# A change to a kernel

A Trainium2 kernel in raw Bass. Each change is traced through the code before it is run; then its result is given, and at the end why.

## The inputs

From the reference program:

~~~python
kernel_name = 'mk_dlrm_tower_d1_rec_r8_636a32'
~~~

The reference program's inputs, by name, type and shape:

~~~text
dense_ctx: float32 [512, 16]
ids: int32 [512, 27]
tbl_0: float32 [1250, 128]
tbl_1: float32 [12500, 128]
tbl_2: float32 [125000, 128]
tbl_3: float32 [1000, 128]
tbl_4: float32 [1000, 128]
tbl_5: float32 [1250, 128]
tbl_6: float32 [1250, 128]
tbl_7: float32 [1000, 128]
tbl_8: float32 [1000, 128]
tbl_9: float32 [1250, 128]
tbl_10: float32 [1250, 128]
tbl_11: float32 [12500, 128]
tbl_12: float32 [1000, 128]
tbl_13: float32 [1000, 128]
tbl_14: float32 [12500, 128]
tbl_15: float32 [12500, 128]
tbl_16: float32 [1000, 128]
tbl_17: float32 [1250, 128]
tbl_18: float32 [1250, 128]
tbl_19: float32 [1000, 128]
tbl_20: float32 [1000, 128]
tbl_21: float32 [1250, 128]
tbl_22: float32 [12500, 128]
tbl_23: float32 [1250, 128]
tbl_24: float32 [12500, 128]
tbl_25: float32 [1250, 128]
tbl_26: float32 [1000, 128]
W_top1: float32 [367, 512]
b_top1: float32 [512]
W_top2: float32 [512, 256]
b_top2: float32 [256]
W_top3: float32 [256, 1]
~~~

## The kernel

This version passes the check below. Parts that the changes do not touch are left out, as marked.

~~~python
from contextlib import ExitStack
import concourse.bass as bass
from concourse import mybir
F32 = mybir.dt.float32
F32R = mybir.dt.float32r
I32 = mybir.dt.int32
U32 = mybir.dt.uint32
ALU = mybir.AluOpType
ACT = mybir.ActivationFunctionType
P = 128
QUAD = 32
QUADS = P // QUAD
BANK = 512
TGROUP = 4
EXACT_ROWS = 4096
ROWBUFS = 24
WARMUP = 5
WARM_AGAIN = 5
TABLEBUFS = 4
HOTBUFS = 16
HIGHS_FIRST = 4
HOTS_FIRST = 2
BOTH_FIRST = 3
LOW_PIECE = 4
# ... lines 25 to 47 stand in the diff
    DROWS, B = dense.shape[1:]
    D = gathered[0].shape[1]
    H1 = w1.shape[2]
    H2 = w2.shape[2]
    OB1, OB2 = H1 // P, H2 // P
    PR = 125
# ... lines 54 to 56 left out
    FIRST = [sum(WIDTH[:p]) for p in range(NSETS)]
    PER_ROW = [picked[FIRST[p]].shape[0] // PR for p in range(NSETS)]
    HOT = [sum(PER_ROW[:p]) for p in range(NSETS + 1)]
    MOST = max(PER_ROW)
    SET_OF = [p for p in range(NSETS) for _ in range(WIDTH[p])]
    BLOCKS = P // QUADS
    REGION = 16
    REGIONS = BLOCKS // REGION
    assert D == P and B == CHUNKS * P == BANK and F <= QUAD - DROWS and OB1 == 4 and OB2 == 2
    assert HOT[WHOLE] % HOTBUFS == MOST and WHOLE % 2 == 1 and min(WIDTH[WHOLE:]) == PAIR
    assert min(PER_ROW) == MOST and MOST % LOW_PIECE == 0 and max(WIDTH) <= PAIR and HOT[NSETS] - HOT[WHOLE] == HOTBUFS == 2 * MOST and HALVED == 2
    assert all(picked[i].shape[0] == PR * PER_ROW[SET_OF[i]] <= EXACT_ROWS for i in range(K))
    LOW = low_columns(F)
    MOVED = moved_row(1, F)
# ... lines 71 to 93 stand in the diff
        def ps(name, shape):
            return ctx.enter_context(nc.psum_tensor(name, shape, F32))
        def sem(name):
            return ctx.enter_context(nc.semaphore(name))
        idx = sb("idx", [P, CHUNKS, F - K], I32)
        rows = sb("rows", [P, ROWBUFS, D])
        with ExitStack() as loading:
            ids_int = sb("ids_int", [P, B], I32, within=loading)
        embT = sb("embT", [P, B, QUAD])
        pairs = sb("pairs", [P, CHUNKS, TILES, P])
        ident = sb("ident", [P, P])
# ... lines 105 to 107 left out
        with ExitStack() as picking:
            table = sb("table", [PR, TABLEBUFS, MOST, D], within=picking)
            ids_f = sb("ids_f", [P, B], F32R, within=picking)
            chooser = sb("chooser", [P, K], F32R, within=picking)
            rownum = sb("rownum", [PR, MOST], within=picking)
            wanted = sb("wanted", [PR, 2, PAIR, B], within=picking)
            high = sb("high", [PR, 2, PAIR, MOST, D], F32R, within=picking)
            low = sb("low", [PR, 2, PAIR, MOST, D], F32R, within=picking)
            onehot = sb("onehot", [PR, HOTBUFS, PAIR, B], F32R, within=picking)
        w1_sb = sb("w1_sb", [P, TILES, H1])
        w2_sb = sb("w2_sb", [P, OB1, H2])
        stage = sb("stage", [LOW, 2, LOW, P])
        h1 = sb("h1", [P, 2, OB1, P])
        h2 = sb("h2", [P, 2, OB2, P])
        y_sb = sb("y_sb", [1, B])
        acc = ps("acc", [P, 4, BANK])
        wide = ps("wide", [P, 2, BANK])
        tp = ps("tp", [P, 2, TGROUP, P])
        s_ids = sem("s_ids")
# ... lines 127 to 129 left out
        s_w2 = sem("s_w2")
        s_small = sem("s_small")
        s_dense = sem("s_dense")
# ... lines 133 to 142 stand in the diff
        s_spreadfirst = sem("s_spreadfirst")
        s_wanted = sem("s_wanted")
        s_wantedsecond = sem("s_wantedsecond")
# ... lines 146 to 149 left out
        s_used = sem("s_used")
        s_half = sem("s_half")
        s_pickout = sem("s_pickout")
# ... lines 153 to 164 stand in the diff
        s_h2 = sem("s_h2")
        s_h2out = [sem(f"s_h2out{i}") for i in range(2)]
        s_yacc = sem("s_yacc")
        s_yout = sem("s_yout")
        def h1_order(c):
            return (0, 1, 2, 3) if c % 2 == 0 else (2, 3, 0, 1)
        def h1_bank(c, o):
            return tp[:, o, 0, :] if c == LASTC and o < 2 else acc[:, o, 0:P]
        def h2_bank(c, o):
            return h1_bank(c, h1_order(c)[o])
        def y_bank(c):
            return h2_bank(c, 0)[0:1]
        def h1_done(c, o):
            return c * OB1 + h1_order(c).index(o) + 1
        def h1_left(c, o):
            return 2 * c + h1_order(c).index(o) // 2 + 1
        def moved_count(c):
            return 16 * MOVES * (c // 2 + 1)
# ... lines 183 to 186 left out
        def products(h, columns):
            return wide[:, h, 0:REGION * columns].rearrange("p (g n) -> p g n", g=REGION)
        def sample(c, s, g):
            return c * P + s * BLOCKS + g
        def of_sample(c, s, g, a, b):
# ... lines 192 to 218 stand in the diff
            return copy(stage[:, c % 2, :, b0:b0 + REGION],
# ... lines 220 to 243 stand in the diff
        def _(sp):
            def load_table(i):
                if i >= TABLEBUFS:
                    sp.wait_ge(s_low, i - TABLEBUFS + 1)
                k = PER_ROW[SET_OF[i]]
                rows_of = picked[i].rearrange("(p k) d -> p k d", k=k)
                cut = PR // 16 * 16
                for a, b in ((0, cut), (cut, PR)):
                    sp.dma_start(table[a:b, i % TABLEBUFS, 0:k, :], rows_of[a:b]).then_inc(s_table[i % TABLEBUFS], 16)
            sp.dma_start(idx[:, :, :], ids).then_inc(s_ids, 16)
            sp.wait_ge(s_idszero, 1)
            sp.dma_start(ids_int[0:K, :], ids_picked).then_inc(s_idsp, 16)
            for i in range(K):
                load_table(i)
            sp.dma_start(w3_sb[:, :], w3).then_inc(s_small, 16)
            sp.dma_start(b1_sb[:, :], b1).then_inc(s_small, 16)
            sp.dma_start(b2_sb[:, :], b2).then_inc(s_small, 16)
            sp.wait_ge(s_cleared, 1)
            for r in range(TILES):
                sp.dma_start(pairs[P - DROWS:P, :, r, :],
                             dense[r].rearrange("d (c b) -> d c b", c=CHUNKS)).then_inc(s_dense, 16)
            sp.wait_ge(s_low, K)
            sp.dma_start(w1_sb[:, :, :], w1).then_inc(s_w1, 16)
            sp.dma_start(w2_sb[:, :, :], w2).then_inc(s_w2, 16)
            def move(c):
                for j, (first, last) in enumerate(MOVED_SETS):
                    at = QUAD * j + moved_row(j, F)
                    sp.dma_start(pairs[at:at + last, c, 0:last - first + 1, :],
                                 stage[0:last, c % 2, first - 1:last, :]).then_inc(s_moved[c % 2], 16)
# ... lines 273 to 275 left out
            for c in range(CHUNKS):
                for e in range(2):
                    if c < STAGED:
                        sp.wait_ge(s_pairs[e], REGIONS * (c + 1))
                    else:
                        sp.wait_ge(s_stage[e], c - STAGED + 1)
                        if c < LASTC:
                            sp.wait_ge(s_pairs[e], REGIONS * c + 1)
                move(c)
            for c in range(CHUNKS):
                store_y(c)
            sp.wait_ge(s_y, 16 * CHUNKS)
        @block.gpsimd
        def _(pool):
            nc.gpsimd.iota(rownum[:, :], base=0, pattern=[[1, MOST]], channel_multiplier=MOST,
                           allow_small_or_imprecise_dtypes=True).then_inc(s_rownum, 1)
            nc.gpsimd.memset(ident[:, :], 0.0).then_inc(s_zeroident, 1)
            pool.wait_ge(s_zeroident, 1)
            nc.gpsimd.affine_select(out=ident[:, :], in_=ident[:, :], compare_op=ALU.not_equal, fill=1.0,
# ... lines 295 to 301 stand in the diff
                            pool.wait_ge(s_tp, groups_before(n - ROWBUFS))
                        pool.indirect_dma_start(
# ... lines 304 to 309 stand in the diff
                if p >= 1:
                    pe.wait_ge(s_wanted, p)
                if p == 1:
                    pe.wait_ge(s_wantedsecond, 1)
                for t in range(WIDTH[p]):
                    last = nc.tensor.matmul(wide[:, t, :], chooser[:, FIRST[p] + t:FIRST[p] + t + 1].to_broadcast([P, P]), ids_f[:, :],
# ... lines 316 to 319 left out
            def pick(p):
                def times(part, t, k, start, stop):
                    return nc.tensor.matmul(acc[:, pick_bank(p, t), :], part[:, p % 2, t, k, :],
# ... lines 323 to 325 left out
                first = HIGHS_FIRST if p == 0 else 1
                for t in range(WIDTH[p]):
                    pe.wait_ge(s_high, FIRST[p] + t + 1)
                    for k in range(first):
# ... lines 330 to 340 left out
                for k in range(first, PER_ROW[p]):
# ... lines 342 to 344 left out
                    for t in range(WIDTH[p]):
                        times(high, t, k, False, False)
                        last = times(low, t, k, False, k == PER_ROW[p] - 1)
                    last.then_inc(s_used, 1)
            def pick_half(p, half, k0, k1):
                cols = slice(half * (B // 2), (half + 1) * (B // 2))
# ... lines 351 to 357 left out
                for k in range(k0, k1):
# ... lines 359 to 362 left out
                    for t in range(WIDTH[p]):
                        for part in (high, low):
                            last = nc.tensor.matmul(acc[:, pick_bank(p, t), cols], part[:, p % 2, t, k, :],
                                                    onehot[:, (HOT[p] + k) % HOTBUFS, t, cols],
                                                    start=(k == 0 and part is high),
                                                    stop=(k == PER_ROW[p] - 1 and part is low))
# ... lines 369 to 395 stand in the diff
                        pe.wait_ge(s_emb[bank], (groups + 1 - bank) // 2)
                    if n >= 2:
                        for e in range(2):
                            pe.wait_ge(s_pairs[e], n - 1)
                for g in range(part * (REGION // 2), (part + 1) * (REGION // 2)):
                    for s in range(QUADS):
                        last = nc.tensor.matmul(products(h, columns)[QUAD * s:QUAD * s + columns, g, :],
                                                of_sample(c, s, h * REGION + g, 0, columns),
# ... lines 404 to 422 stand in the diff
                                            start=(r == 0), stop=(r == TILES - 1))
                if r == TILES - 1:
                    last.then_inc(s_h1, 1)
            def bank_free(c, o):
                if c == 0:
# ... lines 428 to 435 stand in the diff
                    pe.wait_ge(s_h2out[1], c)
                else:
                    pe.wait_ge(s_h1out[o % 2], h1_left(c - 1, o))
            def layer1(c, blocks):
                pe.wait_ge(s_moved[c % 2], moved_count(c))
                if c == STAGED:
                    for e in range(2):
                        pe.wait_ge(s_pairs[e], REGIONS * (c + 1))
# ... lines 444 to 449 stand in the diff
                    i = order[n]
                    pe.wait_ge(s_h1out[i % 2], h1_left(c, i))
                    for o in range(OB2):
                        if n == 0 and o == 1:
                            pe.wait_ge(s_h1out[order[1] % 2], h1_left(c, order[1]))
# ... lines 455 to 458 left out
            def layer3(c):
                for i in range(OB2):
                    pe.wait_ge(s_h2out[i], c + 1)
                    last = nc.tensor.matmul(y_bank(c), w3_sb[:, i:i + 1], h2[:, c % 2, i, :],
                                            start=(i == 0), stop=(i == OB2 - 1))
                last.then_inc(s_yacc, 1)
            pe.wait_ge(s_ident, 1)
            for _ in range(WARMUP):
                nc.tensor.matmul(acc[:, 0, 0:P], ident[:, :], ident[:, :], start=True, stop=True)
# ... lines 468 to 470 left out
            for _ in range(WARM_AGAIN):
# ... lines 472 to 501 left out
            gram(1, 0, 0)
            pick_half(b, 1, 4, 6)
            gram(1, 0, 1)
            pick_half(b, 1, 6, MOST)
            gram(1, 1, 0)
            transposes(10)
            gram(1, 1, 1)
            pe.wait_ge(s_w1, 16)
            pe.wait_ge(s_small, 48)
            pe.wait_ge(s_dense, 16 * TILES)
            layer1(0, h1_order(0))
# ... lines 513 to 516 left out
            layer3(0)
            transposes(13)
            layer1(1, h1_order(1))
            transposes(14)
            layer2(1, (0, 1))
            gram(2, 0, 0)
            layer2(1, (2, 3))
# ... lines 524 to 559 stand in the diff
            def one_hot(p, k):
                n = HOT[p] + k
                if n >= HOTBUFS:
# ... lines 563 to 566 left out
            def both_hot(half, k, done):
                cols = slice(half * (B // 2), (half + 1) * (B // 2))
                return nc.vector.tensor_scalar(onehot[:, k:k + MOST + 1:MOST, :, cols], wanted[:, :, :, cols],
                                               rownum[:, k:k + 1], None, ALU.is_equal).then_inc(done, 1)
            def split_low(i):
# ... lines 572 to 576 left out
                for a in range(0, k, LOW_PIECE):
                    last = nc.vector.tensor_tensor(low[:, p % 2, t, a:a + LOW_PIECE, :],
                                                   table[:, i % TABLEBUFS, a:a + LOW_PIECE, :],
                                                   high[:, p % 2, t, a:a + LOW_PIECE, :].bitcast(F32), ALU.subtract)
                last.then_inc(s_low, 1)
            def transposed(n):
                dve.wait_ge(s_tp, n + 1)
                emb_out(nc.vector.tensor_copy, n).then_inc(s_emb[n % 2], 1)
            def gram_out(c, h):
                dve.wait_ge(s_gram, c * REGIONS + h + 1)
                if c >= 2 and h == 0:
                    dve.wait_ge(s_moved[c % 2], moved_count(c - 2))
                pairs_out(nc.vector.tensor_copy, c, h, (0, 1)).then_inc(s_pairs[0], 1)
# ... lines 590 to 614 stand in the diff
                        dve.wait_ge(s_h1, h1_done(c, o))
                        nc.vector.tensor_scalar(h1[:, c % 2, o, :], h1_bank(c, o), b1_sb[:, o:o + 1], 0.0,
                                                ALU.add, ALU.max).then_inc(s_h1out[0], 1)
            def h2_block(c):
                dve.wait_ge(s_h2, c * OB2 + 1)
                nc.vector.tensor_scalar(h2[:, c % 2, 0, :], h2_bank(c, 0), b2_sb[:, 0:1], 0.0,
                                        ALU.add, ALU.max).then_inc(s_h2out[0], 1)
            def y_row(c):
                dve.wait_ge(s_yacc, c + 1)
                nc.vector.tensor_copy(y_sb[0:1, c * P:(c + 1) * P], y_bank(c)).then_inc(s_yout, 1)
            nc.vector.memset(ids_int[:, :], 0).then_inc(s_idszero, 1)
            dve.wait_ge(s_ident, 1)
            nc.vector.tensor_copy(chooser[:, :], ident[:, 0:K]).then_inc(s_chooser, 1)
# ... lines 628 to 630 left out
            nc.vector.tensor_copy(wanted[:, 0, 1, :], wide[0:PR, 1, :]).then_inc(s_wantedsecond, 1)
# ... lines 632 to 648 left out
                        split_low(FIRST[WHOLE + 1] + t)
                dve.wait_ge(s_used, HOT[WHOLE - 1] + k + 1)
                both_hot(0, k, s_onehot)
# ... lines 652 to 657 stand in the diff
            dve.wait_ge(s_onehot_rest, MOST)
            gram_out(0, 0)
            transposed(9)
# ... lines 661 to 664 left out
            h1_blocks(0, h1_order(0))
            h2_block(0)
            transposed(12)
            y_row(0)
            h1_blocks(1, h1_order(1))
            transposed(14)
# ... lines 671 to 693 stand in the diff
            def split_high(i):
                p, t = SET_OF[i], i - FIRST[SET_OF[i]]
                k = PER_ROW[p]
# ... lines 697 to 699 left out
                nc.scalar.copy(high[:, p % 2, t, 0:k, :], table[:, i % TABLEBUFS, 0:k, :]).then_inc(s_high, 1)
            def wanted_out(p):
# ... lines 702 to 704 left out
                nc.scalar.copy(wanted[:, p % 2, 0:WIDTH[p], :], wide[0:PR, 0:WIDTH[p], :]).then_inc(s_wanted, 1)
            def picked_out(p):
                act.wait_ge(s_used, HOT[p + 1])
                bank = pick_bank(p, 0)
                nc.scalar.copy(embT[:, :, FIRST[p]:FIRST[p] + WIDTH[p]],
                               acc[:, bank:bank + WIDTH[p], :].rearrange("d t b -> d b t"),
                               ).then_inc(s_pickout, 1)
            def half_out(p, half):
                act.wait_ge(s_half, half_done(p, half))
                cols = slice(half * (B // 2), (half + 1) * (B // 2))
                bank = pick_bank(p, 0)
                nc.scalar.copy(embT[:, cols, FIRST[p]:FIRST[p] + WIDTH[p]],
                               acc[:, bank:bank + WIDTH[p], cols].rearrange("d t b -> d b t"),
                               ).then_inc(s_halfout, 1)
            def transposed(n):
                act.wait_ge(s_tp, n + 1)
                emb_out(nc.scalar.copy, n).then_inc(s_emb[n % 2], 1)
            def gram_out(c, h):
                act.wait_ge(s_gram, c * REGIONS + h + 1)
                if c >= 2 and h == 0:
                    act.wait_ge(s_moved[c % 2], moved_count(c - 2))
                pairs_out(nc.scalar.copy, c, h, (2, 3)).then_inc(s_pairs[1], 1)
# ... lines 727 to 749 stand in the diff
                        act.wait_ge(s_h1, h1_done(c, o))
                        nc.scalar.activation(h1[:, c % 2, o, :], h1_bank(c, o), ACT.Relu,
                                             bias=b1_sb[:, o:o + 1]).then_inc(s_h1out[1], 1)
# ... lines 753 to 757 left out
            nc.scalar.copy(wanted[:, 0, 0, :], wide[0:PR, 0, :]).then_inc(s_wanted, 1)
# ... lines 759 to 764 left out
            for p in range(WHOLE):
# ... lines 766 to 776 left out
                if p == 0:
                    nc.scalar.mul(pairs[:, :, :, :].rearrange("p c r b -> p (c r b)"),
                                  ident[:, 0:1].to_broadcast([P, CHUNKS * TILES * P]), 0.0).then_inc(s_cleared, 1)
# ... lines 780 to 792 left out
            h1_blocks(0, h1_order(0))
# ... lines 794 to 796 left out
            h1_blocks(1, h1_order(1))
            h2_block(1)
# ... lines 799 to 815 stand in the diff
    import numpy as np
    import concourse.bacc as bacc
    from concourse.bass_utils import run_bass_kernel_spmd
    ids, dense, w1 = inputs["ids"], inputs["dense_ctx"], inputs["W_top1"]
    B, F = ids.shape
    h1 = w1.shape[1]
    drows = dense.shape[1] // TILES
    order = slot_order(F)
    slot_of = {t: n for n, t in enumerate(order)}
    placed = np.zeros((QUADS, QUAD, TILES, h1), w1.dtype)
    pair = 0
    for t in range(F):
        for u in range(t + 1, F):
            lower, upper = sorted((slot_of[t], slot_of[u]))
            placed[pair_place(lower, upper, F)] = w1[pair]
# ... lines 831 to 838 stand in the diff
        "b1": inputs["b_top1"].reshape(-1, P).T,
        "w2": inputs["W_top2"].reshape(h1 // P, P, -1).transpose(1, 0, 2),
        "b2": inputs["b_top2"].reshape(-1, P).T,
        "w3": inputs["W_top3"].reshape(-1, P).T,
# ... lines 843 to 848 stand in the diff
        a = np.ascontiguousarray(a)
        arrays[f"in_{name}_dram"] = a
        ap[name] = nc.dram_tensor(f"in_{name}_dram", a.shape, mybir.dt.from_np(a.dtype), kind="ExternalInput").ap()
# ... lines 852 to 857 stand in the diff
~~~

## The check

Each version is built for the chip and then run in the instruction-level simulator with its race detector on. The run must end, and the outputs must be finite and agree with the reference within bounds. A version can fail by a data race, a semaphore race, a deadlock, NaN or inf, wrong values, a read of memory that it has not written, or a refusal by the build. The simulator fills memory that was never written with NaN and refuses most reads of bytes that still belong to an earlier tile.

## Change 1, to the kernel above

~~~diff
--- before.py
+++ after.py
@@ -25,23 +25,28 @@
 TILES = 4
 PAIR = 2
 HALVED = 2
-LATE_TILES = 2
+QUARTERS = 4
 MOVED_SETS = ((1, 4), (5, 7), (8, 10))
 SETS = ((3, 4), (7, 8), (12, 13), (16, 19), (20, 26))
 PICKED = tuple(t for tables in SETS for t in tables)
+ALONE = 2
+LOW_BANK = 1
 def low_columns(features):
     return features - 1 - QUADS * TILES
+def first_upper(j):
+    return {0: 8, 1: 0, 2: 1, 3: 9}[j]
 def pair_place(lower, upper, features):
-    low = low_columns(features)
-    if upper > low:
-        return (upper - low - 1) % QUADS, lower, (upper - low - 1) // QUADS
+    n = upper - low_columns(features) - 1
+    if n >= 0:
+        j = 1 + n % 2 if n < 8 else 3 * (n % 2)
+        return j, lower, (n - first_upper(j)) // 2
     j = [first <= upper <= last for first, last in MOVED_SETS].index(True)
     return j, moved_row(j, features) + lower, upper - MOVED_SETS[j][0]
 def moved_row(j, features):
     return features - 1 if j == 0 else features - 1 - QUADS
 def slot_order(features):
-    return list(PICKED) + [t for t in range(features) if t not in PICKED]
-def dlrm_tower(nc, ids, ids_picked, dense, picked, gathered, w1, b1, w2, b2, w3, out):
+    return list(PICKED) + [ALONE] + [t for t in range(features) if t not in PICKED and t != ALONE]
+def dlrm_tower(nc, ids, ids_picked, dense, picked, gathered, joined, w1, b1, w2, b2, w3, out):
     K = len(picked)
     F = K + len(gathered)
     CHUNKS = ids.shape[1]
@@ -71,23 +76,26 @@
     MOVES = len(MOVED_SETS)
     assert LOW == MOVED_SETS[-1][1] and CHUNKS == 4
     assert all(moved_row(j, F) + last <= QUAD for j, (first, last) in enumerate(MOVED_SETS))
-    assert all(last - first + 1 <= (TILES if j == 0 else TILES - 1) for j, (first, last) in enumerate(MOVED_SETS))
+    assert all(last - first + 1 <= TILES for first, last in MOVED_SETS)
+    assert QUADS == 4 and TILES == 4 and LOW + 8 <= MOVED and LOW + QUADS * TILES + 1 == F
     assert w1.shape[1] == TILES
-    LATE = F - QUADS * LATE_TILES
-    LATE_COLUMNS = F - LATE
     GROUP_STARTS = [K + n for n in (0, 3, 6, 9, 13, 17)]
     GROUPS = list(zip(GROUP_STARTS[:-1], GROUP_STARTS[1:]))
     NG = len(GROUPS)
-    END = CHUNKS * NG - 1
     LASTC = CHUNKS - 1
+    ALONE_GROUP = LASTC * NG
     STAGED = LASTC - 1
-    EARLY_GROUPS = LASTC * NG + sum(b <= LATE for a, b in GROUPS)
+    PART = P // QUARTERS
+    STRIP = PART // QUADS
+    PARTS = F - K - 1
+    WHOLES = QUARTERS // 2
     HALF = TGROUP // 2
-    assert REGION * (LATE - 1) <= BANK
     WHILE_PICKING = (1, 3, 5, 6, 7)
     assert NG == 5 and LOW <= K and max(b - a for a, b in GROUPS) <= TGROUP and NSETS == 5
-    assert GROUP_STARTS[NG] == F and LATE in GROUP_STARTS and GROUP_STARTS[NG - 1] == F - TGROUP
-    assert BLOCKS * LATE_COLUMNS <= BANK
+    assert GROUP_STARTS[NG] == F and PARTS == TGROUP * len(joined) and QUARTERS == len(joined) == TGROUP == P // QUAD
+    assert (CHUNKS * (F - K) - 1 - ROWBUFS) // (F - K) < LASTC and LASTC * NG % 2 == 1
+    assert all(table.shape[0] < 1 << 24 for table in joined)
+    assert WHOLES * STRIP * (F - 1) <= BANK and PART // 2 * LOW <= BANK
     with ExitStack() as ctx:
         def sb(name, shape, dt=F32, within=ctx):
             return within.enter_context(nc.sbuf_tensor(name, shape, dt))
@@ -133,10 +141,12 @@
         s_y = sem("s_y")
         s_rownum = sem("s_rownum")
         s_table = [sem(f"s_table{i}") for i in range(TABLEBUFS)]
-        s_gath = [[sem(f"s_gath{c}_{q}") for q in range(NG)] for c in range(CHUNKS)]
+        s_gath = [[sem(f"s_gath{c}_{q}") for q in range(NG if c < LASTC else 1)] for c in range(CHUNKS)]
+        s_quarter = [[sem(f"s_quarter{q}_{i}") for i in range(2)] for q in range(QUARTERS)]
         s_zeroident = sem("s_zeroident")
         s_ident = sem("s_ident")
         s_cleared = sem("s_cleared")
+        s_offset = sem("s_offset")
         s_idsf = sem("s_idsf")
         s_chooser = sem("s_chooser")
         s_spread = sem("s_spread")
@@ -153,12 +163,15 @@
         s_halfout = sem("s_halfout")
         s_tp = sem("s_tp")
         s_emb = [sem(f"s_emb{i}") for i in range(2)]
-        s_embend = [sem(f"s_embend_{e}") for e in ("dve", "act")]
+        s_qtp = [sem(f"s_qtp{i}") for i in range(2)]
+        s_qemb = [sem(f"s_qemb_{e}") for e in ("dve", "act")]
+        s_qgram = sem("s_qgram")
+        s_lowgram = sem("s_lowgram")
+        s_lowout = [sem(f"s_lowout_{e}") for e in ("dve", "act")]
+        s_qpairs = [sem(f"s_qpairs_{e}") for e in ("dve", "act")]
         s_gram = sem("s_gram")
         s_pairs = [sem(f"s_pairs_{e}") for e in ("dve", "act")]
         s_stage = [sem(f"s_stage_{e}") for e in ("dve", "act")]
-        s_lategram = sem("s_lategram")
-        s_late = [sem(f"s_late_{e}") for e in ("dve", "act")]
         s_moved = [sem(f"s_moved{i}") for i in range(2)]
         s_h1 = sem("s_h1")
         s_h1out = [sem(f"s_h1out{i}") for i in range(2)]
@@ -192,27 +205,30 @@
             return embT[:, sample(c, s, g):sample(c, s, g) + 1, a:b].rearrange("d o t -> d (o t)")
         def row(c, t):
             return rows[:, (c * (F - K) + t - K) % ROWBUFS, :]
+        def quarter_row(q, f):
+            return rows[:, (LASTC * (F - K) + 1 + q * TGROUP + f) % ROWBUFS, :]
+        def group(n):
+            return GROUPS[n % NG] if n < ALONE_GROUP else (K, K + 1)
         def groups_before(n):
             c, t = n // (F - K), n % (F - K) + K
             return c * NG + sum(a <= t for a, b in GROUPS)
         def emb_out(copy, n):
-            c, (a, b) = n // NG, GROUPS[n % NG]
+            c, (a, b) = n // NG, group(n)
             return copy(embT[:, c * P:(c + 1) * P, a:b], tp[:, n % 2, 0:b - a, :].rearrange("d t b -> d b t"))
-        def end_out(copy, bank):
-            a = F - TGROUP + HALF * bank
-            return copy(embT[:, LASTC * P:(LASTC + 1) * P, a:a + HALF],
-                        tp[:, bank, 0:HALF, :].rearrange("d t b -> d b t"))
-        def columns_out(copy, c, h, s, rows_of, tiles, quadrants=range(QUADS)):
+        def quarter_out(copy, q, part):
+            b0 = LASTC * P + q * PART
+            a = K + 1 + part * HALF * TGROUP
+            return copy(embT[:, b0:b0 + PART, a:a + HALF * TGROUP],
+                        tp[:, part, 0:HALF, :].rearrange("d f (i m) -> d m (f i)", m=PART))
+        def kept_rows(j):
+            return MOVED if j in (1, 2) else F - 1
+        def columns_out(copy, c, h, s):
             b0 = s * BLOCKS + h * REGION
-            for j in quadrants:
-                last = copy(pairs[QUAD * j:QUAD * j + rows_of.shape[0], c, tiles, b0:b0 + REGION],
-                            rows_of[:, :, j:j + QUADS * (tiles.stop - tiles.start - 1) + 1:QUADS]
+            for j in range(QUADS):
+                n = LOW + first_upper(j)
+                last = copy(pairs[QUAD * j:QUAD * j + kept_rows(j), c, :, b0:b0 + REGION],
+                            products(h, F - 1)[QUAD * s:QUAD * s + kept_rows(j), :, n:n + 2 * TILES - 1:2]
                             .rearrange("p g r -> p r g"))
-            return last
-        def some_quadrants(copy, c, h, strips, quadrants):
-            for s in strips:
-                last = columns_out(copy, c, h, s, products(h, F - 1)[QUAD * s:QUAD * s + F - 1, :, LOW:F - 1],
-                                   slice(0, TILES), quadrants)
             return last
         def stage_out(copy, c, h, s, columns):
             b0 = s * BLOCKS + h * REGION
@@ -220,24 +236,38 @@
                         products(h, columns)[QUAD * s:QUAD * s + LOW, :, 0:LOW].rearrange("p g r -> p r g"))
         def pairs_out(copy, c, h, strips):
             for s in strips:
-                columns_out(copy, c, h, s, products(h, F - 1)[QUAD * s:QUAD * s + F - 1, :, LOW:F - 1], slice(0, TILES))
+                columns_out(copy, c, h, s)
                 last = stage_out(copy, c, h, s, F - 1)
             return last
-        def early_out(copy, h, strips):
-            for s in strips:
-                last = columns_out(copy, LASTC, h, s, products(h, LATE - 1)[QUAD * s:QUAD * s + LATE - 1, :, LOW:LATE - 1],
-                                   slice(0, TILES - LATE_TILES))
+        def found_first():
+            return wide[:, 0, 0:WHOLES * STRIP * (F - 1)].rearrange("p (q g n) -> p q g n", q=WHOLES, n=F - 1)
+        def found_later(q):
+            return wide[:, 1 - q % 2, 0:STRIP * (F - 1 - LOW)].rearrange("p (g n) -> p g n", g=STRIP)
+        def found_low():
+            return acc[:, LOW_BANK, 0:PART // 2 * LOW].rearrange("p (g n) -> p g n", n=LOW)
+        def low_out(copy, s):
+            b0 = WHOLES * PART + s * (PART // 2)
+            return copy(stage[:, LASTC % 2, :, b0:b0 + PART // 2],
+                        found_low()[QUAD * s:QUAD * s + LOW, :, :].rearrange("p g r -> p r g"))
+        def first_stage_out(copy, s):
+            return copy(stage[:, LASTC % 2, :, 0:WHOLES * PART]
+                        .rearrange("p r (q b) -> p r q b", q=WHOLES)[:, :, :, s * STRIP:(s + 1) * STRIP],
+                        found_first()[QUAD * s:QUAD * s + LOW, :, :, 0:LOW].rearrange("p q g r -> p r q g"))
+        def first_out(copy, s):
+            for j in range(QUADS):
+                n = LOW + first_upper(j)
+                last = copy(pairs[QUAD * j:QUAD * j + kept_rows(j), LASTC, :, 0:WHOLES * PART]
+                            .rearrange("p r (q b) -> p r q b", q=WHOLES)[:, :, :, s * STRIP:(s + 1) * STRIP],
+                            found_first()[QUAD * s:QUAD * s + kept_rows(j), :, :, n:n + 2 * TILES - 1:2]
+                            .rearrange("p q g r -> p r q g"))
             return last
-        def late_out(copy, tiles, quadrants, strips):
-            r0, r1 = tiles
-            count = F - 1 if r1 == TILES else MOVED
-            found = wide[:, 0, 0:BLOCKS * LATE_COLUMNS].rearrange("p (g n) -> p g n", n=LATE_COLUMNS)
-            for s in strips:
-                for j in quadrants:
-                    n = QUADS * (r0 - TILES + LATE_TILES) + j
-                    last = copy(pairs[QUAD * j:QUAD * j + count, LASTC, r0:r1, s * BLOCKS:(s + 1) * BLOCKS],
-                                found[QUAD * s:QUAD * s + count, :, n:n + QUADS * (r1 - r0 - 1) + 1:QUADS]
-                                .rearrange("p g r -> p r g"))
+        def later_out(copy, q, s):
+            b0 = q * PART + s * STRIP
+            for j in range(QUADS):
+                n = first_upper(j)
+                last = copy(pairs[QUAD * j:QUAD * j + kept_rows(j), LASTC, :, b0:b0 + STRIP],
+                            found_later(q)[QUAD * s:QUAD * s + kept_rows(j), :, n:n + 2 * TILES - 1:2]
+                            .rearrange("p g r -> p r g"))
             return last
         block = ctx.enter_context(nc.Block())
         @block.sync
@@ -295,7 +325,7 @@
                                     base=0, pattern=[[-1, P]], channel_multiplier=1).then_inc(s_ident, 1)
             pool.wait_ge(s_ids, 16)
             for c in range(CHUNKS):
-                for q, (a, b) in enumerate(GROUPS):
+                for q, (a, b) in enumerate(GROUPS if c < LASTC else [(K, K + 1)]):
                     for t in range(a, b):
                         n = c * (F - K) + t - K
                         if n >= ROWBUFS:
@@ -304,6 +334,15 @@
                             row(c, t), None, gathered[t - K],
                             bass.IndirectOffsetOnAxis(ap=idx[:, c, t - K:t - K + 1].bitcast(U32), axis=0),
                         ).then_inc(s_gath[c][q], 16)
+            pool.wait_ge(s_offset, 1)
+            for q in range(QUARTERS):
+                for f in range(TGROUP):
+                    m = 1 + q * TGROUP + f
+                    pool.wait_ge(s_tp, groups_before(LASTC * (F - K) + m - ROWBUFS))
+                    pool.indirect_dma_start(
+                        quarter_row(q, f), None, joined[f],
+                        bass.IndirectOffsetOnAxis(ap=idx[:, LASTC, m:m + 1].bitcast(U32), axis=0),
+                    ).then_inc(s_quarter[q][f // HALF], 16)
         @block.tensor
         def _(pe):
             def spread(p):
@@ -369,27 +408,26 @@
                 if k1 == PER_ROW[p]:
                     last.then_inc(s_half, 1)
             def transposes(n):
-                c, (a, b) = n // NG, GROUPS[n % NG]
+                c, (a, b) = n // NG, group(n)
                 pe.wait_ge(s_gath[c][n % NG], 16 * (b - a))
                 if n >= 2:
                     pe.wait_ge(s_emb[n % 2], n // 2)
                 for t in range(a, b):
                     last = nc.tensor.transpose(tp[:, n % 2, t - a, :], row(c, t), ident[:, :])
                 last.then_inc(s_tp, 1)
-            def last_transposes():
-                pe.wait_ge(s_gath[LASTC][NG - 1], 16 * TGROUP)
-                for n in range(TGROUP):
-                    bank = n // HALF
-                    if n == HALF * bank:
-                        pe.wait_ge(s_emb[bank], (END + 1 - bank) // 2)
-                    last = nc.tensor.transpose(tp[:, bank, n % HALF, :], row(LASTC, F - TGROUP + n),
-                                               ident[:, :])
-                    if n == HALF * bank + HALF - 1:
-                        last.then_inc(s_tp, 1)
+            def quarter_transposes(q, part):
+                pe.wait_ge(s_quarter[q][part], 16 * HALF)
+                if q == 0:
+                    pe.wait_ge(s_emb[part], (ALONE_GROUP + 1) // 2)
+                else:
+                    pe.wait_ge(s_qemb[part], q)
+                for n in range(HALF):
+                    last = nc.tensor.transpose(tp[:, part, n, :], quarter_row(q, part * HALF + n), ident[:, :])
+                last.then_inc(s_qtp[part], 1)
             def gram(c, h, part):
                 n = c * REGIONS + h
-                columns = F - 1 if c < LASTC else LATE - 1
-                groups = NG * (c + 1) if c < LASTC else EARLY_GROUPS
+                columns = F - 1
+                groups = NG * (c + 1)
                 if part == 0:
                     pe.wait_ge(s_halfout, HALVED * (c // 2 + 1))
                     for bank in range(2):
@@ -404,19 +442,34 @@
                                                 of_sample(c, s, h * REGION + g, 1, columns + 1), start=True, stop=True)
                 if part == 1:
                     last.then_inc(s_gram, 1)
-            def late_gram(part):
-                if part == 0:
-                    for e in range(2):
-                        pe.wait_ge(s_embend[e], 1)
-                        pe.wait_ge(s_emb[e], (END + 1 - e) // 2)
-                        pe.wait_ge(s_pairs[e], REGIONS * LASTC + 1)
-                for g in range(part * (BLOCKS // 2), (part + 1) * (BLOCKS // 2)):
+            def low_gram():
+                pe.wait_ge(s_emb[ALONE_GROUP % 2], (ALONE_GROUP + 1) // 2)
+                for g in range(PART // 2):
                     for s in range(QUADS):
-                        last = nc.tensor.matmul(wide[QUAD * s:QUAD * s + F - 1, 0, g * LATE_COLUMNS:(g + 1) * LATE_COLUMNS],
-                                                of_sample(LASTC, s, g, 0, F - 1),
-                                                of_sample(LASTC, s, g, LATE, F), start=True, stop=True)
-                if part == 1:
-                    last.then_inc(s_lategram, 1)
+                        b = LASTC * P + WHOLES * PART + s * (PART // 2) + g
+                        last = nc.tensor.matmul(found_low()[QUAD * s:QUAD * s + LOW, g, :],
+                                                embT[:, b:b + 1, 0:LOW].rearrange("d o t -> d (o t)"),
+                                                embT[:, b:b + 1, 1:LOW + 1].rearrange("d o t -> d (o t)"),
+                                                start=True, stop=True)
+                last.then_inc(s_lowgram, 1)
+            def quarter_gram(q):
+                for e in range(2):
+                    pe.wait_ge(s_qemb[e], q + 1)
+                    if q == 0:
+                        pe.wait_ge(s_pairs[e], REGIONS * STAGED + 1)
+                    if q == 2:
+                        pe.wait_ge(s_pairs[e], REGIONS * LASTC)
+                    if q == 3:
+                        pe.wait_ge(s_qpairs[e], 1)
+                for g in range(STRIP):
+                    for s in range(QUADS):
+                        b = LASTC * P + q * PART + s * STRIP + g
+                        place = found_first()[:, q] if q < WHOLES else found_later(q)
+                        last = nc.tensor.matmul(place[QUAD * s:QUAD * s + F - 1, g, :],
+                                                embT[:, b:b + 1, 0:F - 1].rearrange("d o t -> d (o t)"),
+                                                embT[:, b:b + 1, (1 if q < WHOLES else LOW + 1):F]
+                                                .rearrange("d o t -> d (o t)"), start=True, stop=True)
+                last.then_inc(s_qgram, 1)
             def layer1_tiles(c, o, tiles):
                 for r in tiles:
                     last = nc.tensor.matmul(h1_bank(c, o), w1_sb[:, r, o * P:(o + 1) * P], pairs[:, c, r, :],
@@ -428,8 +481,11 @@
                     pe.wait_ge(s_halfout, 2 * HALVED)
                     return
                 before = h1_order(c - 1)
+                if c == STAGED and o == LOW_BANK:
+                    for e in range(2):
+                        pe.wait_ge(s_lowout[e], 1)
                 if c == LASTC and o < 2:
-                    pe.wait_ge(s_embend[o], 1)
+                    pe.wait_ge(s_qemb[o], QUARTERS)
                 elif o == before[0]:
                     pe.wait_ge(s_yout, c)
                 elif o == before[1]:
@@ -444,6 +500,14 @@
                 for o in blocks:
                     bank_free(c, o)
                     layer1_tiles(c, o, range(TILES))
+            def last_layer1(o, b0, b1):
+                if b0 == 0:
+                    bank_free(LASTC, o)
+                for r in range(TILES):
+                    last = nc.tensor.matmul(h1_bank(LASTC, o)[:, b0:b1], w1_sb[:, r, o * P:(o + 1) * P],
+                                            pairs[:, LASTC, r, b0:b1], start=(r == 0), stop=(r == TILES - 1))
+                if b1 == P:
+                    last.then_inc(s_h1, 1)
             def layer2(c, steps=range(OB1)):
                 order = h1_order(c)
                 for n in steps:
@@ -524,36 +588,38 @@
             gram(2, 0, 1)
             transposes(15)
             gram(2, 1, 0)
+            gram(2, 1, 1)
             layer3(1)
-            gram(2, 1, 1)
-            transposes(16)
-            transposes(17)
-            gram(LASTC, 0, 0)
-            gram(LASTC, 0, 1)
-            gram(LASTC, 1, 0)
-            gram(LASTC, 1, 1)
-            layer1(2, h1_order(2)[0:2])
-            transposes(18)
-            layer1(2, h1_order(2)[2:4])
+            quarter_transposes(0, 0)
+            quarter_transposes(0, 1)
+            low_gram()
+            quarter_gram(0)
+            quarter_transposes(1, 0)
+            quarter_transposes(1, 1)
+            quarter_gram(1)
+            layer1(2, h1_order(2))
+            quarter_transposes(2, 0)
+            quarter_transposes(2, 1)
             layer2(2, (0, 1))
-            last_transposes()
+            quarter_gram(2)
             layer2(2, (2, 3))
-            late_gram(0)
-            late_gram(1)
+            quarter_transposes(3, 0)
+            quarter_transposes(3, 1)
             pe.wait_ge(s_moved[LASTC % 2], moved_count(LASTC))
             for e in range(2):
-                pe.wait_ge(s_pairs[e], REGIONS * CHUNKS)
-            for o in h1_order(LASTC):
-                bank_free(LASTC, o)
-                layer1_tiles(LASTC, o, range(TILES - LATE_TILES))
-            for n in range(LATE_TILES):
-                r = TILES - LATE_TILES + n
-                for e in range(2):
-                    pe.wait_ge(s_late[e], n + 1)
-                for o in h1_order(LASTC):
-                    layer1_tiles(LASTC, o, range(r, r + 1))
+                pe.wait_ge(s_qpairs[e], 2)
+            ready = (QUARTERS - 1) * PART
+            order = h1_order(LASTC)
+            last_layer1(order[0], 0, ready)
+            quarter_gram(QUARTERS - 1)
+            for o in order[1:]:
+                last_layer1(o, 0, ready)
+            layer3(2)
+            for e in range(2):
+                pe.wait_ge(s_qpairs[e], QUARTERS - 1)
+            for o in order:
+                last_layer1(o, ready, P)
             layer2(LASTC)
-            layer3(2)
             layer3(LASTC)
         @block.vector
         def _(dve):
@@ -590,25 +656,34 @@
             def staged(c, h):
                 dve.wait_ge(s_gram, c * REGIONS + h + 1)
                 for s in (0, 1):
-                    stage_out(nc.vector.tensor_copy, c, h, s, F - 1)
-                some_quadrants(nc.vector.tensor_copy, c, h, (0, 1), range(1, QUADS - 1)).then_inc(s_stage[0], 1)
-            def parted(c, h):
-                some_quadrants(nc.vector.tensor_copy, c, h, (0, 1), (0, QUADS - 1)).then_inc(s_pairs[0], 1)
-            def early_stage(part):
-                dve.wait_ge(s_gram, LASTC * REGIONS + part + 1)
-                if part == 0:
-                    dve.wait_ge(s_moved[LASTC % 2], moved_count(LASTC - 2))
+                    last = stage_out(nc.vector.tensor_copy, c, h, s, F - 1)
+                last.then_inc(s_stage[0], 1)
+            def rest_out(c, h):
                 for s in (0, 1):
-                    last = stage_out(nc.vector.tensor_copy, LASTC, part, s, LATE - 1)
-                if part == REGIONS - 1:
-                    last.then_inc(s_stage[0], 1)
-            def early_columns(part):
-                early_out(nc.vector.tensor_copy, part, (0, 1)).then_inc(s_pairs[0], 1)
-            def late_part():
-                dve.wait_ge(s_lategram, 1)
-                late_out(nc.vector.tensor_copy, (TILES - LATE_TILES, TILES), (0, QUADS - 1), (0, 1))
-                for r in range(TILES - LATE_TILES, TILES):
-                    late_out(nc.vector.tensor_copy, (r, r + 1), range(1, QUADS - 1), (0, 1)).then_inc(s_late[0], 1)
+                    last = columns_out(nc.vector.tensor_copy, c, h, s)
+                last.then_inc(s_pairs[0], 1)
+            def quarter_transposed(q):
+                dve.wait_ge(s_qtp[0], q + 1)
+                quarter_out(nc.vector.tensor_copy, q, 0).then_inc(s_qemb[0], 1)
+            def low_staged():
+                dve.wait_ge(s_lowgram, 1)
+                dve.wait_ge(s_moved[LASTC % 2], moved_count(LASTC - 2))
+                for s in (0, 1):
+                    last = low_out(nc.vector.tensor_copy, s)
+                last.then_inc(s_lowout[0], 1)
+            def first_quarters():
+                dve.wait_ge(s_qgram, WHOLES)
+                for s in (0, 1):
+                    last = first_stage_out(nc.vector.tensor_copy, s)
+                last.then_inc(s_stage[0], 1)
+                for s in (0, 1):
+                    last = first_out(nc.vector.tensor_copy, s)
+                last.then_inc(s_qpairs[0], 1)
+            def later_quarter(q):
+                dve.wait_ge(s_qgram, q + 1)
+                for s in (0, 1):
+                    last = later_out(nc.vector.tensor_copy, q, s)
+                last.then_inc(s_qpairs[0], 1)
             def h1_blocks(c, blocks):
                 for o in blocks:
                     if o % 2 == 0:
@@ -652,6 +727,14 @@
             for k in range(MOST):
                 both_hot(1, k, s_onehot_rest)
             transposed(6)
+            dve.wait_ge(s_ids, 16)
+            for f in range(TGROUP):
+                begins = 0
+                for i in range(1, TGROUP):
+                    begins += gathered[1 + f * TGROUP + i - 1].shape[0]
+                    part = idx[i * PART:(i + 1) * PART, LASTC, 1 + f:1 + PARTS:TGROUP]
+                    last = nc.vector.tensor_scalar(part, part, begins, None, ALU.add)
+            last.then_inc(s_offset, 1)
             transposed(7)
             dve.wait_ge(s_cleared, 1)
             dve.wait_ge(s_small, 48)
@@ -671,23 +754,21 @@
             h2_block(1)
             gram_out(2, 0)
             staged(2, 1)
-            transposed(16)
             y_row(1)
-            parted(2, 1)
-            early_stage(0)
-            early_columns(0)
-            early_stage(1)
-            early_columns(1)
-            h1_blocks(2, h1_order(2)[0:2])
-            transposed(18)
-            h1_blocks(2, h1_order(2)[2:4])
-            dve.wait_ge(s_tp, END + 1)
-            end_out(nc.vector.tensor_copy, 0).then_inc(s_embend[0], 1)
+            quarter_transposed(0)
+            rest_out(2, 1)
+            low_staged()
+            quarter_transposed(1)
+            first_quarters()
+            h1_blocks(2, h1_order(2))
+            quarter_transposed(2)
+            later_quarter(2)
+            quarter_transposed(3)
             h2_block(2)
-            late_part()
+            later_quarter(3)
+            y_row(2)
             h1_blocks(LASTC, h1_order(LASTC))
             h2_block(LASTC)
-            y_row(2)
             y_row(LASTC)
         @block.scalar
         def _(act):
@@ -727,23 +808,34 @@
             def staged(c, h):
                 act.wait_ge(s_gram, c * REGIONS + h + 1)
                 for s in (2, 3):
-                    stage_out(nc.scalar.copy, c, h, s, F - 1)
-                some_quadrants(nc.scalar.copy, c, h, (2, 3), range(1, QUADS - 1)).then_inc(s_stage[1], 1)
-            def early_stage(part):
-                act.wait_ge(s_gram, LASTC * REGIONS + part + 1)
-                if part == 0:
-                    act.wait_ge(s_moved[LASTC % 2], moved_count(LASTC - 2))
+                    last = stage_out(nc.scalar.copy, c, h, s, F - 1)
+                last.then_inc(s_stage[1], 1)
+            def rest_out(c, h):
                 for s in (2, 3):
-                    last = stage_out(nc.scalar.copy, LASTC, part, s, LATE - 1)
-                if part == REGIONS - 1:
-                    last.then_inc(s_stage[1], 1)
-            def early_columns(part):
-                early_out(nc.scalar.copy, part, (2, 3)).then_inc(s_pairs[1], 1)
-            def late_part():
-                act.wait_ge(s_lategram, 1)
-                late_out(nc.scalar.copy, (TILES - LATE_TILES, TILES), (0, QUADS - 1), (2, 3))
-                for r in range(TILES - LATE_TILES, TILES):
-                    late_out(nc.scalar.copy, (r, r + 1), range(1, QUADS - 1), (2, 3)).then_inc(s_late[1], 1)
+                    last = columns_out(nc.scalar.copy, c, h, s)
+                last.then_inc(s_pairs[1], 1)
+            def quarter_transposed(q):
+                act.wait_ge(s_qtp[1], q + 1)
+                quarter_out(nc.scalar.copy, q, 1).then_inc(s_qemb[1], 1)
+            def low_staged():
+                act.wait_ge(s_lowgram, 1)
+                act.wait_ge(s_moved[LASTC % 2], moved_count(LASTC - 2))
+                for s in (2, 3):
+                    last = low_out(nc.scalar.copy, s)
+                last.then_inc(s_lowout[1], 1)
+            def first_quarters():
+                act.wait_ge(s_qgram, WHOLES)
+                for s in (2, 3):
+                    last = first_stage_out(nc.scalar.copy, s)
+                last.then_inc(s_stage[1], 1)
+                for s in (2, 3):
+                    last = first_out(nc.scalar.copy, s)
+                last.then_inc(s_qpairs[1], 1)
+            def later_quarter(q):
+                act.wait_ge(s_qgram, q + 1)
+                for s in (2, 3):
+                    last = later_out(nc.scalar.copy, q, s)
+                last.then_inc(s_qpairs[1], 1)
             def h1_blocks(c, blocks):
                 for o in blocks:
                     if o % 2 == 1:
@@ -799,17 +891,17 @@
             gram_out(2, 0)
             transposed(15)
             staged(2, 1)
-            transposed(17)
-            some_quadrants(nc.scalar.copy, 2, 1, (2, 3), (0, QUADS - 1)).then_inc(s_pairs[1], 1)
-            early_stage(0)
-            early_columns(0)
-            early_stage(1)
-            early_columns(1)
+            quarter_transposed(0)
+            rest_out(2, 1)
+            low_staged()
+            quarter_transposed(1)
+            first_quarters()
             h1_blocks(2, h1_order(2))
-            act.wait_ge(s_tp, END + 2)
-            end_out(nc.scalar.copy, 1).then_inc(s_embend[1], 1)
+            quarter_transposed(2)
+            later_quarter(2)
             h2_block(2)
-            late_part()
+            quarter_transposed(3)
+            later_quarter(3)
             h1_blocks(LASTC, h1_order(LASTC))
             h2_block(LASTC)
 def kernel(**inputs):
@@ -831,8 +923,12 @@
             pair += 1
     placed[QUADS - 1, QUAD - drows:] = w1[pair:].reshape(TILES, drows, h1).transpose(1, 0, 2)
     K = len(PICKED)
+    part = P // QUARTERS
+    laid_ids = np.array(ids[:, order[K:]].reshape(B // P, P, F - K).transpose(1, 0, 2))
+    laid_ids[:, -1, 1:] = (np.asarray(ids)[-P:, order[K + 1:]].reshape(QUARTERS, part, TGROUP, TGROUP)
+                           .transpose(3, 1, 0, 2).reshape(P, QUARTERS * TGROUP))
     laid = {
-        "ids": ids[:, order[K:]].reshape(B // P, P, F - K).transpose(1, 0, 2),
+        "ids": laid_ids,
         "ids_picked": ids[:, order[:K]].T,
         "dense": dense.T.reshape(TILES, drows, B),
         "w1": placed.reshape(P, TILES, h1),
@@ -843,6 +939,9 @@
     }
     for t in range(F):
         laid[f"tbl_{t}"] = inputs[f"tbl_{t}"]
+    for f in range(TGROUP):
+        first = K + 1 + f * TGROUP
+        laid[f"join_{f}"] = np.concatenate([inputs[f"tbl_{t}"] for t in order[first:first + TGROUP]])
     nc = bacc.Bacc("TRN2", target_bir_lowering=False, num_devices=1)
     arrays, ap = {}, {}
     for name, a in laid.items():
@@ -852,6 +951,7 @@
     out = nc.dram_tensor("out_y_dram", (B // P, 1, P), F32, kind="ExternalOutput").ap()
     tables = [ap[f"tbl_{t}"] for t in order]
     dlrm_tower(nc, ap["ids"], ap["ids_picked"], ap["dense"], tables[:K], tables[K:],
+               [ap[f"join_{f}"] for f in range(TGROUP)],
                ap["w1"], ap["b1"], ap["w2"], ap["b2"], ap["w3"], out)
     r = run_bass_kernel_spmd(nc, [arrays], core_ids=[0])
     return r.results[0]["out_y_dram"].reshape(B, 1)
~~~

### Trace

1. Hunks in order:
- Constants and layout: `QUARTERS`, `ALONE`, `LOW_BANK`, `first_upper`, new `pair_place`, new `slot_order`, argument `joined`.
- Asserts: F = 27 (LOW = 10), K = 10, NG = 5, ALONE_GROUP = 15, PART = 32, STRIP = 8, PARTS = 16, WHOLES = 2.
- Semaphores: `s_quarter`, `s_offset`, `s_qtp`, `s_qemb`, `s_qgram`, `s_lowgram`, `s_lowout`, `s_qpairs`; the late ones go.
- Copy helpers for `embT`, `pairs`, `stage`, reading `tp`, `wide`, `acc` bank 1.
- Pool: 16 gathers from joined tables after `s_offset`.
- PE: quarter transposes, `low_gram`, `quarter_gram`, `last_layer1`, new order.
- DVE and ACT: matching bodies; DVE adds offsets into `idx`.
- Host: permuted ids of chunk 3, `join_f` arrays.

2. Weight layout. For n = upper-11: n = 0..7 go to quadrants 1 and 2, tiles 0..3; n = 8..15 go to 0 (even) and 3 (odd). Copies take columns `n:n + 2 * TILES - 1:2` with n = 10+first_upper: quadrant 1 gives 10,12,14,16, quadrant 3 gives 19,21,23,25 of 26. These match `pair_place`. Do 22 kept rows lose a pair in quadrants 1 and 2? The largest upper there is 18, so lower ≤ 17. Moved rows start at 22 (26 in quadrant 0, 4 tiles) and dense rows lie at 27 or above; nothing overlaps. The unwritten rest is zero from `s_cleared`.

3. Does dropping the old quadrant ordering let `move(2)` meet `rest_out(2, 1)`? Move rows are 26..29, 32+22..28 and 64+22..31; `kept_rows` stops at 26, 22, 22. The bytes are disjoint.

4. Host ids: reshape gives (q, m, f, i), transposed to (i, m, q, f): partition 32i+m, column 4q+f. `join_f` concatenates slots 11+4f+i. DVE slices `1 + f:1 + PARTS:TGROUP`, that is 1+f+4q, partitions 32i, and adds row counts of `gathered[1 + f * TGROUP + i - 1]`, slot 11+4f+i-1. For i = 1 begins is table 0's length, for i = 3 the sum of three. It agrees. The Trainium skill's VectorE page has integers exact only below 2^24; the assert on `table.shape[0]` gives that. Start partitions 32, 64, 96 are quadrant starts.

5. Could the in-place add race with gathers? DVE waits `s_ids` 16; earlier gathers read chunks 0..2 and column 0 of chunk 3, which the adds never touch. Quarter gathers wait `s_offset`, raised by the last of 12 in-order DVE instructions.

6. Row slots: quarters use n = 52..67, slots 4..19; alone uses n = 51, slot 3. The wait is groups_before(28) = 9 for the first, groups_before(43) = 14 for the last; `s_tp` gets there from chunk 1 and 2 transposes, which precede any quarter work on PE. `s_quarter[q][part]` takes two DMAs and PE waits 32, the full total, so a mixed partial count cannot satisfy it. Pool reaches the `s_offset` wait only after issuing everything that DVE's `transposed(6)` needs: no cycle.

7. `quarter_out`: "d f (i m) -> d m (f i)", f step 128, i step 32, merges to one step of 32, count 8. The target is slot 11+8·part, giving 11+4f+i. Correct. Bank reuse: q = 0 waits `s_emb[part]` 8 (even 0..14, odd 1..15, 8 each); later q waits `s_qemb[part]` ≥ q.

8. `low_gram` writes acc bank 1, 160 floats. Last users: h1(1,1), whose reader is awaited by `layer2(1, (2, 3))` earlier on PE; h2 of chunk 1 lives in banks 2 and 3. Afterwards `bank_free(2, 1)` waits both `s_lowout`. Slots 0..10 are in place: picked ones through `s_halfout` 4 in gram 2, slot 10 through `s_emb[1]` 8, since ACT runs `transposed(15)`. Samples 64+16s+g match `low_out`.

9. `wide`: q = 0, 1 fill bank 0 with 2·8·26 = 416 floats after `s_pairs` ≥ 5 (region (2,0) read). q = 2 takes bank 1 after `s_pairs` ≥ 6. q = 3 takes bank 0 after `s_qpairs` ≥ 1. DVE reads strips 0,1 and ACT strips 2,3, different quadrants, which the PSUM page allows in one bank. Sample q·32+8s+g matches `first_out` and `later_out`; later columns 0..15 match stops of at most 16.

10. `stage[:, 1]`: `low_staged` waits `s_moved[1]` 48; first quarters write 0..63, low writes 64..127. `s_stage` reaches 2, SP's wait for c = 3. Move(3) is thus after both. `s_moved[1]` cannot pass 48 before both engines have passed that wait.

11. Split `last_layer1`: columns 0:96 are a closed group (r = 0..3); later 96:128 starts anew in the same bank. The start clears bits, not data, and nothing more adds to 0:96. `s_h1` rises once per block, in order. Banks for chunk 3: acc 2, 3 after `s_h1out` 6 each; tp 0, 1 after `s_qemb` 4. `layer3(2)` writes acc 0 after `s_h2out` 3, no live user there.

12. Deadlock walk. PE: transposes(0,·), low_gram, gram 0, transposes 1, gram 1. DVE: y_row(1) (PE did `layer3(1)`), quarter 0, rest, low, quarter 1, first. Each is met. `layer1(2)` needs move(2): `s_stage` 1, `s_pairs` 5, reached. Quarter 2 transposes come before `layer2(2, (0, 1))`; DVE/ACT reach them after h1 of chunk 2. `s_qpairs` 2 precedes ACT's `h2_block(2)`, whose layer 2 is already issued. `quarter_gram(3)` needs `s_qemb` 4: ACT gives it after `h2_block(2)`. `layer3(2)` needs DVE's `h2_block(2)`, placed before `later_quarter(3)`. Final wait is `s_qpairs` 3: first, 2, 3. Met.

13. Operand rules: `first_out` has three free dims on each side; fp32 throughout; the output runs are 8 long. Removed names (`END`, `LATE`, `s_late`) show no use in printed lines; the omitted parts of PE, DVE and ACT cannot be checked for them. No SBUF or PSUM growth.

14. No fault was found. The riskiest new access is the joined gather through rewritten `idx`, closed by `pool.wait_ge(s_offset, 1)`; the next is acc bank 1, closed by `pe.wait_ge(s_lowout[e], 1)`. The residual doubt is a builder rule on the int32 add or the merged rearrange. The forecast is a pass.

Verdict before the run: it passes the check (chance of passing: 84 in 100).

### Result

The version passed the check. It also gave the right result on a Trainium2 chip.

## Why change 1 passed

A near version failed with a data race:

~~~text
PsumBankConflict: PSUM bank conflict (core 0): DVE READ(tp) and the earlier PE WRITE(tp) both use PSUM bank 6, partitions 0-31, and nothing orders them: the earlier instruction is PE instruction #736 and engine DVE is only synchronized with PE instructions through #735.
Prior Instruction I-1295 :  PE Matmult wait:S[s_emb0]>=8 out=[dt.float32@tp_set+384:[[1024, 128], [1, 128]]] in=[dt.float32@ident_set:[[128, 128], [1, 128]], dt.float32@rows_set+896:[[3072, 128], [1, 128]]] start_tensor_calc=True stop_tensor_calc=True is_transpose=True tile_size=(128, 128) tile_position=(0, 0)  update:S[s_qtp1]++1
[cut]
~~~

From that version to this one (the hunks that bear on the fault; 7 others are left out):

~~~diff
--- before.py
+++ after.py
@@ -213,9 +216,9 @@
             c, (a, b) = n // NG, group(n)
             return copy(embT[:, c * P:(c + 1) * P, a:b], tp[:, n % 2, 0:b - a, :].rearrange("d t b -> d b t"))
-        def quarter_out(copy, q, f0, f1):
+        def quarter_out(copy, q, part):
             b0 = LASTC * P + q * PART
-            a = K + 1
-            return copy(embT[:, b0:b0 + PART, a + TGROUP * f0:a + TGROUP * f1],
-                        tp[:, q % 2, f0:f1, :].rearrange("d f (i m) -> d m (f i)", m=PART))
+            a = K + 1 + part * HALF * TGROUP
+            return copy(embT[:, b0:b0 + PART, a:a + HALF * TGROUP],
+                        tp[:, part, 0:HALF, :].rearrange("d f (i m) -> d m (f i)", m=PART))
         def kept_rows(j):
             return MOVED if j in (1, 2) else F - 1
@@ -341,5 +343,5 @@
                         quarter_row(q, f), None, joined[f],
                         bass.IndirectOffsetOnAxis(ap=idx[:, LASTC, m:m + 1].bitcast(U32), axis=0),
-                    ).then_inc(s_quarter[q][f // (TGROUP - 1)], 16)
+                    ).then_inc(s_quarter[q][f // HALF], 16)
         @block.tensor
         def _(pe):
@@ -415,12 +417,11 @@
                 last.then_inc(s_tp, 1)
             def quarter_transposes(q, part):
-                f0, f1 = ((0, TGROUP - 1), (TGROUP - 1, TGROUP))[part]
-                pe.wait_ge(s_quarter[q][part], 16 * (f1 - f0))
-                if q < 2:
-                    pe.wait_ge(s_emb[q], (ALONE_GROUP + 1) // 2)
+                pe.wait_ge(s_quarter[q][part], 16 * HALF)
+                if q == 0:
+                    pe.wait_ge(s_emb[part], (ALONE_GROUP + 1) // 2)
                 else:
-                    pe.wait_ge(s_qemb[part], q - 1)
-                for f in range(f0, f1):
-                    last = nc.tensor.transpose(tp[:, q % 2, f, :], quarter_row(q, f), ident[:, :])
+                    pe.wait_ge(s_qemb[part], q)
+                for n in range(HALF):
+                    last = nc.tensor.transpose(tp[:, part, n, :], quarter_row(q, part * HALF + n), ident[:, :])
                 last.then_inc(s_qtp[part], 1)
             def gram(c, h, part):
@@ -658,10 +665,11 @@
             def quarter_transposed(q):
                 dve.wait_ge(s_qtp[0], q + 1)
-                quarter_out(nc.vector.tensor_copy, q, 0, TGROUP - 1).then_inc(s_qemb[0], 1)
+                quarter_out(nc.vector.tensor_copy, q, 0).then_inc(s_qemb[0], 1)
             def low_staged():
                 dve.wait_ge(s_lowgram, 1)
                 dve.wait_ge(s_moved[LASTC % 2], moved_count(LASTC - 2))
                 for s in (0, 1):
-                    low_out(nc.vector.tensor_copy, s)
+                    last = low_out(nc.vector.tensor_copy, s)
+                last.then_inc(s_lowout[0], 1)
             def first_quarters():
                 dve.wait_ge(s_qgram, WHOLES)
@@ -809,10 +817,11 @@
             def quarter_transposed(q):
                 act.wait_ge(s_qtp[1], q + 1)
-                quarter_out(nc.scalar.copy, q, TGROUP - 1, TGROUP).then_inc(s_qemb[1], 1)
+                quarter_out(nc.scalar.copy, q, 1).then_inc(s_qemb[1], 1)
             def low_staged():
                 act.wait_ge(s_lowgram, 1)
                 act.wait_ge(s_moved[LASTC % 2], moved_count(LASTC - 2))
                 for s in (2, 3):
-                    low_out(nc.scalar.copy, s)
+                    last = low_out(nc.scalar.copy, s)
+                last.then_inc(s_lowout[1], 1)
             def first_quarters():
                 act.wait_ge(s_qgram, WHOLES)
~~~

The easiest place to break is the split of each quarter's transposes between two readers. PE fills `tp` for part 1 while DVE may already be copying part 0, released by `s_qtp[0]`. The line `nc.tensor.transpose(tp[:, part, n, :], ...)` gives each part its own PSUM bank. DVE's `quarter_out(nc.vector.tensor_copy, q, 0)` reads bank `part` 0 only, and ACT reads bank `part` 1 only. Reuse by the next quarter is held by `pe.wait_ge(s_qemb[part], q)`.

The near version wrote `tp[:, q % 2, f, :]`, with f 0 to 2 as part 0 and f = 3 as part 1. The message shows exactly that write: `tp_set+384` is 3 · 128, it waits `s_emb0`>=8 (q = 0) and raises `s_qtp1`. DVE was ordered only through the preceding PE instruction, #735, the last of part 0, and its copy read the same bank 6. The columns are disjoint.

The deciding rule comes from the message and from the Trainium skill's PSUM page: a PE write and a VectorE read of one bank and quadrant must be ordered, whatever the addresses. The page says the chip raises an error for such a collision. The near version on a chip: not run.

The trace in hindsight. The forecast was right. Step 7 comes nearest to the deciding place: its waits, 8 on `s_emb[part]` and q on `s_qemb[part]`, recount correctly and close reuse across quarters. It does not ask whether PE writing part 1 can meet DVE reading part 0, which the separate banks answer, so the central risk is closed only in half. Step 14 names the `idx` gather and acc bank 1 as riskiest instead. The result settles its open doubts, the int32 add and the merged rearrange, since the version built, passed and ran correctly on a chip. Step 13 rested on left-out parts for removed names; the pass settles that too.

To carry over. When a PSUM fill is split into parts with separate semaphores so that a reader starts on the first part early, check that the parts lie in different banks or quadrants, or that the write of the next part waits for that reader, because disjoint columns of one bank and quadrant still conflict when nothing orders the two accesses.
